# Token mixing, rotary paged window attention, output projection and low-rank adapters

A Trainium2 kernel in raw Bass, and a series of changes to it. Each change is traced through the code, then its result is given.

The kernel handles 128 sequences of 32 rows as 32 tiles; attention runs over 16 groups of 8 sequences, four couples of sequences per group. The Pool queue gathers 88 window blocks per group into `kvbuf`, with the parity `par` choosing one of two slots. The tensor engine transposes the keys into `psK` and the scalar engine copies them into `kT`, while the sync queue carries the values out to the DRAM scratch `d_val` and back, key by key, into `vnat`. For each couple the tensor engine forms scores in `psS`, the scalar and vector engines make the softmax, and the transposed probabilities pass through the two `psP` banks to the value product in `headsT`. Semaphores counted per couple, tile or group order the engines, and the Pool queue orders its own instructions with the chain `ch`.

## The inputs

The reference program's inputs, by name, type and shape:

~~~text
x: float32 [128, 32, 256]
itok_B_0_7: int32 [128]
itok_B_1_198: int32 [128]
itok_Bx257_0_4111: int32 [128, 257]
itok_B_37_3939: int32 [128]
itok_B_0_6: int32 [128]
L0_cond_weights: float32 [8, 32, 32]
L1_cond_weights: float32 [200, 32, 32]
L2_cond_Wq: float32 [256, 256]
L2_cond_Wk: float32 [128, 256]
L2_cond_Wv: float32 [128, 256]
L2_cond_Wo: float32 [256, 256]
L2_cond_q_norm_scale: float32 [32]
L2_cond_k_norm_scale: float32 [32]
L2_cond_k_blocks: float32 [4112, 4, 16, 32]
L2_cond_v_blocks: float32 [4112, 4, 16, 32]
L3_cond_W: float32 [256, 256]
L3_cond_A: float32 [8, 16, 256]
L3_cond_Bm: float32 [8, 256, 16]
L3_cond_scalings: float32 [8]
~~~

## The kernel

This version passes the check below. Parts that the changes do not touch are left out, as marked.

~~~python
from contextlib import ExitStack
import numpy as np
import concourse.bass as bass
from concourse import mybir
ALU = mybir.AluOpType
ACT = mybir.ActivationFunctionType
F32 = mybir.dt.float32
BF16 = mybir.dt.bfloat16
I32 = mybir.dt.int32
AX_X = mybir.AxisListType.X
P = 128
SEQS = 128
ROWS = 32
FEAT = 256
TILES = 32
PAIRS = TILES // 2
SPT = 4
HEADS, KVH, HD = 8, 4, 32
BLOCK = 16
BLKW = KVH * BLOCK * HD
NBLOCKS = 16 * 257
SLOTS = 257
WINDOW = 128
WB = 11
WS = WB
SPG = 8
GROUPS = SEQS // SPG
GR = SPG * WS
KEYS = WB * BLOCK
MAIN = 128
REST = KEYS - MAIN
DUO = 2 * KEYS + 16
P_AT = (0, KEYS + 16, DUO, DUO + KEYS + 16)
V_AT = (0, 64, 32, 96)
ENT = 3 * SEQS
FIRST_ENT = WINDOW // BLOCK
SKIP = 65536
ADAPTERS, RANK = 8, 16
UNITS = 4
COUPLES = SEQS // 2
CPG = SPG // 2
KV = 2 * KVH * HD
W_PARTS = (1024, 512, 512, 256, 256)
NEG = -1.0e30
EPS = 1e-6
MAGIC = 12582912.0
TWO_PI = 6.283185307179586
# ... lines 48 to 51 left out
    def __init__(self, engine, sem):
        self.engine, self.sem, self.base, self.n = engine, sem, 0, 0
    def mark(self, instruction):
        instruction.then_inc(self.sem, 1)
        self.n += 1
    def wait(self):
        self.engine.wait_ge(self.sem, self.base + self.n)
    def link(self, instruction):
        self.mark(instruction)
        self.wait()
    def start(self, base):
        self.base, self.n = base, 0
def spread(ap, axis, n):
    ap = ap.unsqueeze(axis)
    shape = list(ap.shape)
    shape[axis] = n
    return ap.broadcast_to(shape)
def drop(ap):
    return ap.rearrange("p o n -> p (o n)")
def wait_from(engine, sem, value):
    if isinstance(value, int) and value <= 0:
        return
    engine.wait_ge(sem, value)
def build(nc, x, subj, cond, table, lens, adapt, w0, w1, weights, qns, kns, kv, lsc, out):
    with ExitStack() as ctx:
        ctx.enter_context(nc.allow_non_contiguous_dma(reason="index columns and adapter factors"))
        def sb(name, shape, dt=F32):
            return ctx.enter_context(nc.sbuf_tensor(name, shape, dt))
        def sem(name):
            return ctx.enter_context(nc.semaphore(name))
        def dram(name, shape, dt=F32):
            return nc.dram_tensor(name, shape, dt).ap()
        d_mix = dram("mix_scratch", [2, SEQS, ROWS * ROWS])
        d_ent = dram("entry_scratch", [SEQS, 3])
        d_win = dram("window_scratch", [2, SEQS, WS], I32)
        d_row = dram("row_scratch", [SEQS, ROWS], I32)
        d_new = dram("new_scratch", [ENT * BLOCK, 2 * KVH * HD])
        xres = sb("xres", [P, TILES, FEAT])
        qtres = sb("qtres", [P, TILES, 256])
        kvbuf = sb("kvbuf", [P, 2, BLOCK * KV])
        r1 = sb("window", [P, 2 * BLOCK * KV])
        region = r1[:].rearrange("p (a n) -> p a n", a=2)
        rp = sb("rope", [P, TILES * 4 * HD])
        rope = rp[:].rearrange("p (t w d) -> p t w d", w=4, d=HD)
        ident = sb("ident", [P, P])
        work2 = sb("work2", [P, 3072])
        wts = sb("wts", [P, sum(W_PARTS)])
        w_at = [sum(W_PARTS[:k]) for k in range(len(W_PARTS))]
        wqkvT, woT, w3T, laT = (wts[:, a:a + n].rearrange("p (c n) -> p c n", c=2) for a, n in zip(w_at[:4], W_PARTS))
        lbT = wts[:, w_at[4]:]
        mixw = work2[:, 0:2048].rearrange("p (l t d) -> p l t d", l=2, t=TILES)
        bdmask = sb("bdmask", [P, SPT, ROWS])
        maskA = sb("maskA", [96, SEQS, ROWS], BF16)
        maskB = sb("maskB", [96, 2, WB, BLOCK], BF16)
        mask4 = sb("mask4", [96, 2, 2, P], BF16)
        admask = sb("admask", [P, SEQS])
        rowidx = sb("rowidx", [P, TILES], I32)
        winidx = sb("winidx", [GR, 2, GROUPS], I32)
        rowcol = sb("rowcol", [P, 2], I32)
        wincol = sb("wincol", [GR, 2, 2], I32)
        kT = r1[:, 0:2 * GR * BLOCK].rearrange("p (u t r) -> p u t r", u=2, t=BLOCK)
        vnat = r1[:, 2 * GR * BLOCK:2 * GR * BLOCK + 2 * SPG * 256].rearrange("p (u b h n) -> p u b h n", u=2, b=SPG, h=2)
        q1 = qtres[:].rearrange("p a n -> p (a n)")
        used = [0]
        def tmp(n, dt=F32):
            a = q1[:, used[0]:used[0] + n]
            used[0] += n
            return a if dt == F32 else a.bitcast(dt)
        eqall = tmp(WB * ENT)
        blk_bc = tmp(ENT)
        e_plus = tmp(ENT)
        v_upper = tmp(ENT)
        v_lower = tmp(ENT)
# ... lines 125 to 136 left out
        sc_bc = sb("sc_bc", [P, ADAPTERS])
        ns_bc = sb("ns_bc", [P, 2, HD])
        idf = sb("idf", [P, 24])
        rem_bc = sb("rem_bc", [P, SEQS])
# ... lines 141 to 169 left out
        sinb = r1[:, 1536:2048].rearrange("p (t j) -> p t j", j=16)
        mix_raw = r1[:, 2048:4096].rearrange("p (l n) -> p l n", l=2)
        wbd = sb("wbd", [P, 2, 2, SPT * ROWS])
        x1s = work2[:, 2048:2560].rearrange("p (j f) -> p j f", j=2)
# ... lines 174 to 182 left out
        prob = rp[:, 0:4 * DUO].rearrange("p (a n) -> p a n", a=2)
        probT = rp[:, 1536:1536 + 1536].rearrange("p (a n) -> p a n", a=2)
        qs = rp[:, 3456:3456 + 512].rearrange("p (a n) -> p a n", a=2)
        negm = sb("negm", [P, 2, KVH])
        sums = sb("sums", [P, 2, KVH])
        rinv = sb("rinv", [P, 2, KVH])
        e1 = early[:].rearrange("p a b n -> p (a b n)")
        oT = e1[:, 256:512].rearrange("p (u n) -> p u n", u=2)
# ... lines 191 to 193 left out
        psS = ctx.enter_context(nc.psum_tensor("score_banks", [P, KVH, 512], F32))
        psP = [ctx.enter_context(nc.psum_tensor(f"probT_bank{i}", [P, 512], F32)) for i in range(2)]
        psK = ctx.enter_context(nc.psum_tensor("keys_bank", [P, 512], F32))
        psZ = ctx.enter_context(nc.psum_tensor("out_bank", [P, 512], F32))
        psMix, psT, psQKV, psQT = [psS[:, 0], psS[:, 1]], [psS[:, 2], psS[:, 3]], psP, [psK, psZ]
        headsT = psP[1][:, 256:384]
        s = {n: sem(n) for n in (
            "ld_mix", "ld_idx", "ld_w", "ld_x", "ld_x_rest", "consts", "maskA", "mix_gather", "mix_store", "mix_load",
            "ent_out", "ent_bc", "win_out", "win_in", "row_out", "row_in", "ent_idx", "angles", "trig",
            "blk_in0", "blk_in1", "blk_st0", "blk_st1", "pool_chain", "dve_chain",
            "wbd", "l0", "x1", "l1", "x2", "xcopy", "xt", "xte", "qkv", "square", "sumsq", "root", "norm",
            "swap", "roped", "vcopy", "qt", "qte", "scat0", "scat1", "vrow", "w3_plus_one",
            "raw0", "raw1", "patched0", "patched1", "v_out0", "v_out1", "v_main0", "v_main1", "v_rest0", "v_rest1",
            "scores", "negmax", "expd", "rinv", "pt0", "pt1", "pte0", "pte1", "pv", "unit", "unite", "tile_in", "normed",
            "ote", "v_zero", "win_idx", "row_idx", "masks",
            "wo", "x3", "xa", "xam", "l3", "y", "out0", "out1")}
        s_scat = [s["scat0"], s["scat1"]]
        s_out = [s["out0"], s["out1"]]
        s_v_out = [s["v_out0"], s["v_out1"]]
        s_v_main, s_v_rest = [s["v_main0"], s["v_main1"]], [s["v_rest0"], s["v_rest1"]]
        s_raw, s_patched = [s["raw0"], s["raw1"]], [s["patched0"], s["patched1"]]
        s_blk_in, s_blk_st = [s["blk_in0"], s["blk_in1"]], [s["blk_st0"], s["blk_st1"]]
        N_IDX = 11
        X_FIRST = 8
        d_new_blocks = d_new.rearrange("(b s t) n -> s b (t n)", s=3, t=BLOCK)
        d_val = dram("value_scratch", [GROUPS, GR * BLOCK, KVH * HD])
        d_patched = d_new.rearrange("(e t) n -> e (t n)", t=BLOCK)
        kvflat = kv.rearrange("n t c -> n (t c)")
        def col(v):
            return v.rearrange("(b o) -> b o", o=1)
        def bcast(v, n):
            return v.partition_broadcast(n)
        block = ctx.enter_context(nc.Block())
        @block.sync
        def _(sp):
            sp.dma_start(mixi[:, 0:1], col(subj)).then_inc(s["ld_mix"], 16)
            sp.dma_start(mixi[:, 1:2], col(cond)).then_inc(s["ld_mix"], 16)
            il = s["ld_idx"]
# ... lines 232 to 264 left out
            for k in range(2):
                sp.dma_start(winidx[:, k, :], d_win[k].rearrange("(g b) i -> (b i) g", b=SPG)).then_inc(s["win_in"], 16)
            with sp.Fori(X_FIRST // 2, PAIRS) as i:
                sp.wait_ge(s["l0"], i * 2 - 1)
                sp.dma_start(xres[:, bass.ds(i * 2, 2), :], x_rows[:, bass.ds(i * 2, 2), :]).then_inc(s["ld_x_rest"], 16)
            def store(m, par):
                sp.wait_ge(s["y"], m + 1)
                sp.dma_start(out.rearrange("(t b) c f -> t (b c) f", b=SPT)[bass.ds(m, 1)].rearrange("t p f -> p (t f)"),
                             ys[:, par, :]).then_inc(s_out[par], 16)
            def values_out(grp, par):
                sp.wait_ge(s_raw[par], (grp - par) * 8 + 16)
                sp.wait_ge(s_patched[par], (grp - par) * 8 + 16)
                sp.dma_start(d_val[bass.ds(grp, 1)].rearrange("o (r t) n -> (o r) t n", t=BLOCK),
                             kvbuf[0:GR, par, :].rearrange("p (t k n) -> p k t n", t=BLOCK, k=2)[:, 1]
                             ).then_inc(s_v_out[par], 16)
            def values_in(grp, par, first):
                sp.wait_ge(s_v_out[par], (grp - par) * 8 + 16)
                if not first:
                    sp.wait_ge(s["pv"], grp * CPG - CPG)
                else:
                    sp.wait_ge(s["v_zero"], 1)
                keys = d_val[bass.ds(grp, 1)].rearrange("o (b k) n -> k (o b) n", b=SPG)
                sp.dma_start(vnat[:, par, :, 0, :], keys[0:MAIN]).then_inc(s_v_main[par], 16)
                for a in range(2):
                    sp.dma_start(vnat[64 * a:64 * a + REST, par, :, 1, 64 * a:64 * a + 64], keys[MAIN:KEYS, :, 64 * a:64 * a + 64]
                                 ).then_inc(s_v_rest[par], 16)
            def step(grp, par):
                values_out(grp, par)
                if not (isinstance(grp, int) and grp == 2):
                    store(grp * 2 - 5, 1)
                store(grp * 2 - 4, 0)
                values_in(grp, par, False)
            sp.wait_ge(s_blk_st[0], 16)
            sp.wait_ge(s_blk_st[1], 32)
            for grp in range(2):
                values_out(grp, grp)
                values_in(grp, grp, True)
            step(2, 0)
            step(3, 1)
            with sp.Fori(2, GROUPS // 2) as two:
                step(two * 2, 0)
                step(two * 2 + 1, 1)
# ... lines 307 to 311 left out
        def _(pool):
# ... lines 313 to 349 left out
            ch.link(g.tensor_copy(maskB[:, 1, REST // BLOCK:WB], maskB[:, 0, 0:MAIN // BLOCK]))
            g.memset(gates[:], 0.0).then_inc(s["masks"], 1)
            pool.wait_ge(s["ld_mix"], 32)
            for l, w in ((0, w0), (1, w1)):
# ... lines 354 to 356 left out
            def entry_gather(e):
                g.indirect_dma_start(region[:, (e + 1) % 2, :], None, kvflat,
                                     bass.IndirectOffsetOnAxis(ap=enti[:, e:e + 1], axis=0),
                                     bounds_check=NBLOCKS - 1, oob_is_err=False).then_inc(s_blk_in[(e + 1) % 2], 16)
            def gate():
                ch.wait()
                ch.mark(g.tensor_tensor(gates[0:1, 0:1], gates[0:1, 1:2], gates[0:1, 2:3], ALU.add))
            def mix_weights(n, j):
                wait_from(pool, s["l1"], n - 1)
                g.tensor_tensor(wbd[:, j].rearrange("p l (b d) -> p l b d", b=SPT),
                                spread(mixw[:, :, bass.ds(n, 1), :].rearrange("p l o d -> p l (o d)"), 2, SPT),
                                spread(bdmask[:], 1, 2), ALU.mult).then_inc(s["wbd"], 1)
            def swap(n, j):
                pool.wait_ge(s["norm"], n + 1)
                wait_from(pool,  s["roped"], n - 1)
                src = qn[:, j, :].rearrange("p (h u d) -> p h u d", u=2, d=16)
                dst = rs[:, j, :].rearrange("p (h u d) -> p h u d", u=2, d=16)
                for a, b, w in ((0, 8, 1), (8, 12, 3)):
                    ins = g.tensor_tensor(dst[:, a:b], src[:, a:b, ::-1, :],
                                          spread(drop(rope[:, bass.ds(n, 1), w, :]).rearrange("p (u d) -> p u d", u=2), 1, b - a),
                                          ALU.mult)
                ins.then_inc(s["swap"], 1)
            def scatter(n, j, first):
                if not first:
                    pool.wait_ge(s_scat[j], (n - j) * 8)
                ch.link(g.tensor_copy(rowcol[:, j:j + 1], rowidx[:, bass.ds(n, 1)]))
                pool.wait_ge(s["roped"], n + 1)
                pool.wait_ge(s["vrow"], n + 1)
                gate()
                g.indirect_dma_start(d_new, bass.IndirectOffsetOnAxis(ap=rowcol[:, j:j + 1], axis=0),
                                     stage[:, j, 256:512], None, bounds_check=ENT * BLOCK - 1, oob_is_err=False
                                     ).then_inc(s_scat[j], 16)
            def part2(i, first, weights):
                for j in range(2):
                    swap(i * 2 + j, j)
                if weights:
                    for j in range(2):
                        mix_weights(i * 2 + 6 + j, j)
                if first:
                    pool.wait_ge(s["row_in"], 16)
                    pool.wait_ge(s_blk_st[0], 16)
                    pool.wait_ge(s_blk_st[1], 32)
                for j in range(2):
                    scatter(i * 2 + j, j, first)
            def tile_in(m, par, first):
                if not first:
                    pool.wait_ge(s["scores"], m * 2 - 2)
                ch.mark(g.tensor_copy(mask4[:, par].rearrange("p q (s u t) -> p (q s) u t", s=2, u=2),
                                      spread(maskA[:, bass.ds(m * SPT, SPT), :], 2, 2)))
                ch.mark(g.tensor_copy(qs[:, par, :], qtres[:, bass.ds(m, 1), :].rearrange("p o n -> p (o n)")))
                ch.wait()
                g.tensor_tensor(gates[0:1, 3:4], gates[0:1, 1:2], gates[0:1, 2:3], ALU.add).then_inc(s["tile_in"], 1)
            def columns(grp, par):
                ch.link(g.tensor_copy(wincol[:, par, :], winidx[:, :, bass.ds(grp, 1)].rearrange("p k o -> p (k o)")))
                gate()
            def from_cache(grp, par):
                g.indirect_dma_start(kvbuf[0:GR, par, :], None, kvflat,
                                     bass.IndirectOffsetOnAxis(ap=wincol[:, par, 0:1], axis=0),
                                     bounds_check=NBLOCKS - 1, oob_is_err=False).then_inc(s_raw[par], 16)
            def from_patched(grp, par):
                pool.wait_ge(s_raw[par], (grp - par) * 8 + 16)
                gate()
                g.indirect_dma_start(kvbuf[0:GR, par, :], None, d_patched,
                                     bass.IndirectOffsetOnAxis(ap=wincol[:, par, 1:2], axis=0),
                                     bounds_check=ENT - 1, oob_is_err=False).then_inc(s_patched[par], 16)
            def fetch(grp, par):
                pool.wait_ge(s["unit"], grp * UNITS - UNITS)
                pool.wait_ge(s_v_out[par], (grp - par) * 8)
                columns(grp, par)
                from_cache(grp, par)
            ch.link(g.memset(kvbuf[0:GR].rearrange("p a n -> p (a n)"), 0.0))
            pool.wait_ge(s["mix_load"], 32)
            for j in range(2):
# ... lines 430 to 443 left out
            for grp in range(2):
                columns(grp, grp)
                from_cache(grp, grp)
            g.memset(vnat[:, :, :, 1, :], 0.0).then_inc(s["v_zero"], 1)
            part2(1, False, True)
            base = ch.base + ch.n
# ... lines 450 to 469 left out
            def part3(grp, par):
                tile_in(grp * 2 - 4, 0, False)
                fetch(grp, par)
                tile_in(grp * 2 - 3, 1, False)
                from_patched(grp, par)
# ... lines 475 to 485 left out
        def _(act):
            a = nc.scalar
            act.wait_ge(s["angles"], 1)
            a.activation(sinb, ang, ACT.Sin)
            a.activation(cosb, kq, ACT.Sin, bias=halfpi[:], scale=-1.0).then_inc(s["trig"], 1)
            def xT_out(n, j):
                act.wait_ge(s["xt"], n + 1)
                wait_from(act, s["qkv"], n - 1)
                a.copy(x2T[:, j].rearrange("p c n -> p (c n)"), psT[j][:, 0:256]).then_inc(s["xte"], 1)
            def keep_x(n, j):
                act.wait_ge(s["xte"], n + 1)
                a.copy(xres[:, bass.ds(n, 1), :].rearrange("p t f -> p (t f)"),
                       x2T[:, j].rearrange("p c n -> p (c n)")).then_inc(s["xcopy"], 1)
            def squares(n, j):
                act.wait_ge(s["qkv"], n + 1)
                wait_from(act, s["sumsq"], n - 1)
                a.activation(sq[:, j, :], psQKV[j][:, 0:384], ACT.Square).then_inc(s["square"], 1)
            def values(n, j):
                wait_from(act, s["vrow"], n - 1)
                a.copy(vnew[:, j, :], psQKV[j][:, 384:512]).then_inc(s["vcopy"], 1)
            def value_rows(n, j, i):
                act.wait_ge(s["vcopy"], n + 1)
                wait_from(act, s_scat[j], i * 16)
                a.copy(stage[:, j, 384:512], vnew[:, j, :]).then_inc(s["vrow"], 1)
            def root(n, j):
                act.wait_ge(s["sumsq"], n + 1)
                wait_from(act, s["norm"], n - 1)
                a.activation(sd[:, j, :], ss[:, j, :], ACT.Sqrt, bias=epsb[:], scale=1.0 / HD).then_inc(s["root"], 1)
            def qT_out(n, j):
                act.wait_ge(s["qt"], n + 1)
                a.copy(qtres[:, bass.ds(n, 1), :].rearrange("p o (b u t) -> p u (o b) t", u=2, b=SPT),
                       psQT[j][:, 0:256].rearrange("p (u b t) -> p u b t", u=2, b=SPT)).then_inc(s["qte"], 1)
# ... lines 518 to 539 left out
            part2(-2, True, False, False, False)
            part2(-1, True, True, False, False)
            part2(0, True, True, True, False)
            with act.Fori(1, PAIRS - 2) as i:
                part2(i, True, True, True, True)
            part2(PAIRS - 2, False, True, True, True)
            part2(PAIRS - 1, False, False, True, True)
            part2(PAIRS, False, False, False, True)
            def unit_out(grp, par, u):
                act.wait_ge(s["unit"], grp * UNITS + (u + 1))
                if not (isinstance(grp, int) and grp < 2):
                    act.wait_ge(s["scores"], grp * CPG - CPG)
                a.copy(kT[:, par, 4 * u:4 * u + 4, :].rearrange("p o r -> p (o r)"), psK[:, 0:4 * GR]).then_inc(s["unite"], 1)
            def exps(c, par, half):
                act.wait_ge(s["negmax"], c * 2 + (half + 1))
                if half == 0 and not (isinstance(c, int) and c < 2):
                    act.wait_ge(s["pt1"], c - 1)
                for h in (2 * half, 2 * half + 1):
                    ins = a.activation(prob[:, par, P_AT[h]:P_AT[h] + KEYS], psS[:, h, 0:KEYS], ACT.Exp, bias=negm[:, par, h:h + 1],
                                       accum_out=sums[:, par, h:h + 1])
                ins.then_inc(s["expd"], 1)
            def probT_out(c, par):
                act.wait_ge(s["pt0"], c + 1)
                if not (isinstance(c, int) and c < 2):
                    act.wait_ge(s["pv"], c - 1)
                a.copy(probT[:, par, 0:512], psP[0][:, :]).then_inc(s["pte0"], 1)
            def heads_out(c, par, m):
                act.wait_ge(s["pv"], c + 1)
                if par == 0:
                    wait_from(act, s["wo"], m)
                a.copy(oT[:, :, 64 * par:64 * par + 64].rearrange("p u (s t) -> p u s t", s=2),
                       headsT.rearrange("p (s u t) -> p u s t", s=2, u=2)).then_inc(s["ote"], 1)
            def y_out(m, par):
                act.wait_ge(s["l3"], m + 1)
                if not (isinstance(m, int) and m < 2):
                    act.wait_ge(s_out[par], (m - par) * 8)
                a.copy(ys[:, par, :], psZ[:, 0:256]).then_inc(s["y"], 1)
            def period(o, k):
                known = isinstance(o, int)
                c, m, par = o * 8 + k, o * 4 + k // 2, k % 2
                first, last = known and c == 0, known and c == COUPLES - 1
                group = o * 2 + k // CPG + 1
                units = k % CPG < 2 and not (known and group >= GROUPS)
                if par == 0 and not (known and m < 2):
                    y_out(m - 2, (k // 2) % 2)
                if not first:
                    heads_out(c - 1, 1 - par, m)
                if not last:
                    exps(c + 1, 1 - par, 0)
                if units:
                    unit_out(group, (k // CPG + 1) % 2, 2 * (k % CPG))
                if not last:
                    exps(c + 1, 1 - par, 1)
                probT_out(c, par)
                if units:
                    unit_out(group, (k // CPG + 1) % 2, 2 * (k % CPG) + 1)
            act.wait_ge(s_blk_st[0], 16)
            act.wait_ge(s_blk_st[1], 32)
            for u in range(UNITS):
                unit_out(0, 0, u)
# ... lines 600 to 612 left out
        def _(dve):
# ... lines 614 to 670 left out
            def add1(n, j):
                dve.wait_ge(s["l0"], n + 1)
                wait_from(dve, s["l1"], n - 1)
                v.tensor_tensor(x1s[:, j, :], xres[:, bass.ds(n, 1), :].rearrange("p o f -> p (o f)"),
                                psMix[j][:, 0:256], ALU.add).then_inc(s["x1"], 1)
            def add2(n, j):
                dve.wait_ge(s["l1"], n + 1)
                wait_from(dve, s["xt"], n - 1)
                v.tensor_tensor(x2s[:, j, :], x1s[:, j, :], psMix[j][:, 0:256], ALU.add).then_inc(s["x2"], 1)
            def sumsq(n, j):
                dve.wait_ge(s["square"], n + 1)
                wait_from(dve, s["root"], n - 1)
                v.tensor_reduce(ss[:, j, :], sq[:, j, :].rearrange("p (h d) -> p h d", d=HD), axis=AX_X,
                                op=ALU.add).then_inc(s["sumsq"], 1)
            def norm(n, j):
                dve.wait_ge(s["root"], n + 1)
                ch.link(v.reciprocal(ri[:, j, :], sd[:, j, :]))
                wait_from(dve, s["swap"], n - 1)
                v.tensor_tensor(qn[:, j, :].rearrange("p (h d) -> p h d", d=HD),
                                psQKV[j][:, 0:384].rearrange("p (h d) -> p h d", d=HD),
                                spread(ri[:, j, :], 2, HD), ALU.mult
                                ).then_inc(s["norm"], 1)
            def rotate(n, j):
                dve.wait_ge(s["norm"], n + 1)
                for a_, b_, w in ((0, 8, 0), (8, 12, 2)):
                    ch.mark(v.tensor_tensor(rc[:, j, 32 * a_:32 * b_].rearrange("p (h d) -> p h d", d=HD),
                                            qn[:, j, 32 * a_:32 * b_].rearrange("p (h d) -> p h d", d=HD),
                                            spread(drop(rope[:, bass.ds(n, 1), w, :]), 1, b_ - a_), ALU.mult))
            def finish(n, j, i):
                ch.wait()
                dve.wait_ge(s["swap"], n + 1)
                wait_from(dve, s["qt"], n - 1)
                wait_from(dve, s_scat[j], i * 16)
                v.tensor_tensor(stage[:, j, 0:384], rc[:, j, :], rs[:, j, :], ALU.add).then_inc(s["roped"], 1)
            def part2(i, s1, s2, s3):
                if s1:
# ... lines 707 to 762 left out
            T = lambda k: tok[:, k, :]
# ... lines 764 to 782 left out
            ch.mark(v.tensor_tensor(T(3), T(0), T(1), ALU.mult))
            ch.mark(v.tensor_tensor(T(5), T(2), T(4), ALU.add))
            ch.wait()
            v.scalar_tensor_tensor(out=rows_i[:], in0=T(3), scalar=-float(SKIP), in1=T(5), op0=ALU.mult,
                                   op1=ALU.add).then_inc(s["row_idx"], 1)
            link(v.tensor_scalar(junk[:, 0:WB], entf[:, 0:WB], 0.0, None, ALU.is_gt))
            link(v.tensor_scalar(junk[:, 16:16 + WB], entf[:, 0:WB], float(SKIP - 1), None, ALU.add))
            v.scalar_tensor_tensor(out=win_i[:, 0, 0:WB], in0=junk[:, 0:WB], scalar=float(SKIP), in1=blkw[:, 0:WB],
                                   op0=ALU.mult, op1=ALU.add).then_inc(s["win_idx"], 1)
            v.scalar_tensor_tensor(out=win_i[:, 1, 0:WB], in0=junk[:, 0:WB], scalar=-float(SKIP), in1=junk[:, 16:16 + WB],
                                   op0=ALU.mult, op1=ALU.add).then_inc(s["win_idx"], 1)
            part2(0, True, True, True)
            part2(1, True, True, True)
# ... lines 796 to 803 left out
            def maxes(c, par, half):
                dve.wait_ge(s["scores"], c + 1)
                v.tensor_reduce(negm[:, par, 2 * half:2 * half + 2], psS[:, 2 * half:2 * half + 2, 0:KEYS],
                                axis=AX_X, op=ALU.max, negate=True).then_inc(s["negmax"], 1)
            def normalise(c, par, half):
                dve.wait_ge(s["expd"], c * 2 + (half + 1))
                v.reciprocal(rinv[:, par, 2 * half:2 * half + 2], sums[:, par, 2 * half:2 * half + 2]).then_inc(s["rinv"], 1)
                dve.wait_ge(s["rinv"], c * 2 + (half + 1))
                for h in (2 * half, 2 * half + 1):
                    at = slice(P_AT[h], P_AT[h] + KEYS)
                    ins = v.tensor_scalar(prob[:, par, at], prob[:, par, at], rinv[:, par, h:h + 1], None, ALU.mult)
                ins.then_inc(s["normed"], 1)
            def probT_out(c, par):
                dve.wait_ge(s["pt1"], c + 1)
                if not (isinstance(c, int) and c < 2):
                    dve.wait_ge(s["pv"], c - 1)
                v.tensor_copy(probT[:, par, 512:768], psP[1][:, 0:256]).then_inc(s["pte1"], 1)
            def add3(m):
                dve.wait_ge(s["wo"], m + 1)
                v.tensor_tensor(x3T, xres[:, bass.ds(m, 1), :].rearrange("p o f -> p (o f)"), psZ[:, 0:256],
                                ALU.add).then_inc(s["x3"], 1)
            def adapt_in(m):
                dve.wait_ge(s["xa"], m + 1)
                v.tensor_tensor(xam.rearrange("p (b t) -> p b t", b=SPT),
                                psZ[:, 256:256 + P].rearrange("p (b t) -> p b t", b=SPT),
                                spread(admask[:, bass.ds(m * SPT, SPT)], 2, ROWS),
                                ALU.mult).then_inc(s["xam"], 1)
            def period(o, k):
                known = isinstance(o, int)
                c, m, par = o * 8 + k, o * 4 + k // 2, k % 2
                first, last = known and c == 0, known and c == COUPLES - 1
                if not last:
                    for half in range(2):
                        maxes(c + 1, 1 - par, half)
                if par == 1 and not (known and m < 1):
                    adapt_in(m - 1)
                probT_out(c, par)
                if not last:
                    normalise(c + 1, 1 - par, 0)
                if par == 0 and not (known and m < 1):
                    add3(m - 1)
                if not last:
                    normalise(c + 1, 1 - par, 1)
            dve.wait_ge(s["qte"], TILES)
# ... lines 848 to 864 left out
        def _(pe):
# ... lines 866 to 868 left out
            def mix0(n, j):
                pe.wait_ge(s["wbd"], n + 1)
                wait_from(pe, s["x2"], n - 1)
                t_.matmul(psMix[j][:, 0:256], wbd[:, j, 0, :],
                          xres[:, bass.ds(n, 1), :].rearrange("p o f -> p (o f)"), start=True, stop=True).then_inc(s["l0"], 1)
            def mix1(n, j):
                pe.wait_ge(s["x1"], n + 1)
                t_.matmul(psMix[j][:, 0:256], wbd[:, j, 1, :], x1s[:, j, :], start=True, stop=True
                          ).then_inc(s["l1"], 1)
            def xT(n, j):
                pe.wait_ge(s["x2"], n + 1)
                wait_from(pe, s["xte"], n - 1)
                for c in range(2):
                    ins = t_.transpose(psT[j][:, P * c:P * c + P], x2s[:, j, P * c:P * c + P], ident[:])
                ins.then_inc(s["xt"], 1)
            def qkv(n, j):
                pe.wait_ge(s["xte"], n + 1)
                wait_from(pe, s["norm"], n - 1)
                wait_from(pe, s["vcopy"], n - 1)
                for c in range(2):
                    ins = t_.matmul(psQKV[j][:, :], x2T[:, j, c, :], wqkvT[:, c, :], start=(c == 0), stop=(c == 1))
                ins.then_inc(s["qkv"], 1)
            def qT(n, j):
                pe.wait_ge(s["roped"], n + 1)
                wait_from(pe, s["qte"], n - 1)
                for u in range(2):
                    ins = t_.transpose(psQT[j][:, P * u:P * u + P], stage[:, j, P * u:P * u + P], ident[:])
                ins.then_inc(s["qt"], 1)
# ... lines 897 to 928 left out
            def unit(grp, par, u):
                wait_from(pe, s["unite"], grp * UNITS + u)
                if u == 0:
                    pe.wait_ge(s_raw[par], (grp - par) * 8 + 16)
                    pe.wait_ge(s_patched[par], (grp - par) * 8 + 16)
                for o in range(4):
                    ins = t_.transpose(psK[:, o * GR:(o + 1) * GR],
                                       kvbuf[0:GR, par, KV * (4 * u + o):KV * (4 * u + o) + P], ident[0:GR, 0:GR])
                ins.then_inc(s["unit"], 1)
            def scores(c, k, grp, m):
                wait_from(pe, s["expd"], c * 2)
                if k % 2 == 0:
                    pe.wait_ge(s["tile_in"], m + 1)
                if k % CPG == 0:
                    pe.wait_ge(s["unite"], grp * UNITS + UNITS)
                par, tile = (k // CPG) % 2, (k // 2) % 2
                for g_ in range(KVH):
                    t_.matmul(psS[:, g_, 0:KEYS], mask4[:, tile, k % 2, :], maskB[:, g_ % 2].rearrange("p o i -> p (o i)"),
                              start=True, stop=True, skip_group_check=True)
                def score(b, g_, n, w, blocks):
                    r = WS * (2 * (k % CPG) + b) + w
                    return t_.matmul(psS[64 * b:64 * b + 64, g_, n:n + BLOCK * blocks],
                                     qs[HD * g_:HD * g_ + HD, tile, P * (k % 2) + 64 * b:P * (k % 2) + 64 * b + 64],
                                     kT[HD * g_:HD * g_ + HD, par, :, r:r + blocks].rearrange("p t r -> p r t"),
                                     start=False, stop=True, skip_group_check=True)
                for b in range(2):
                    for g_ in (1, 3):
                        score(b, g_, 0, MAIN // BLOCK, REST // BLOCK)
                    for g_ in (0, 2):
                        score(b, g_, 0, 0, WB)
                    for g_ in (1, 3):
                        ins = score(b, g_, REST, 0, MAIN // BLOCK)
                ins.then_inc(s["scores"], 1)
            def probs_T(c, par):
                pe.wait_ge(s["normed"], c * 2 + 2)
                wait_from(pe, s["pte0"], c)
                for g_ in range(KVH):
                    ins = t_.transpose(psP[0][:, P * g_:P * g_ + P], prob[:, par, P_AT[g_] + (g_ % 2) * REST:P_AT[g_] + (g_ % 2) * REST + MAIN], ident[:])
                ins.then_inc(s["pt0"], 1)
                wait_from(pe, s["pte1"], c)
                wait_from(pe, s["ote"], c)
                for a in range(2):
                    ins = t_.transpose(psP[1][:, P * a:P * a + P], prob[:, par, DUO * a + MAIN:DUO * a + 2 * MAIN], ident[:])
                ins.then_inc(s["pt1"], 1)
            def values(c, k, grp):
                pe.wait_ge(s["pte0"], c + 1)
                pe.wait_ge(s["pte1"], c + 1)
                if k % CPG == 0:
                    pe.wait_ge(s_v_main[(k // CPG) % 2], (grp - (k // CPG) % 2) * 8 + 16)
                    pe.wait_ge(s_v_rest[(k // CPG) % 2], (grp - (k // CPG) % 2) * 16 + 32)
                wait_from(pe, s["ote"], c)
                for b in range(2):
                    for h in range(2):
                        for g_ in range(KVH):
                            at = (4 + g_ // 2 if h else g_) * P + 64 * b
                            ins = t_.matmul(headsT[HD * g_:HD * g_ + HD, 64 * b:64 * b + 64],
                                            vnat[:, (k // CPG) % 2, 2 * (k % CPG) + b, h, V_AT[g_]:V_AT[g_] + HD],
                                            probT[:, k % 2, at:at + 64],
                                            start=(h == 0), stop=(h == 1), skip_group_check=True)
                ins.then_inc(s["pv"], 1)
            def project(m):
                pe.wait_ge(s["ote"], m * 2 + 2)
                wait_from(pe, s["y"], m)
                for f in range(2):
                    for u in range(2):
                        ins = t_.matmul(psZ[:, P * f:P * f + P], woT[:, u, P * f:P * f + P], oT[:, u, :],
                                        start=(u == 0), stop=(u == 1))
                ins.then_inc(s["wo"], 1)
            def adapter(m):
                pe.wait_ge(s["x3"], m + 1)
                for f in range(2):
                    ins = t_.matmul(psZ[:, 256:256 + P], laT[:, f, :], x3T[:, P * f:P * f + P], start=(f == 0), stop=(f == 1))
                ins.then_inc(s["xa"], 1)
            def final(m):
                pe.wait_ge(s["xam"], m + 1)
                for f in range(2):
                    t_.matmul(psZ[:, 0:256], x3T[:, P * f:P * f + P], w3T[:, f, :], start=(f == 0), stop=False)
                t_.matmul(psZ[:, 0:256], xam, lbT, start=False, stop=True).then_inc(s["l3"], 1)
            def period(o, k):
                known = isinstance(o, int)
                c, m, par = o * 8 + k, o * 4 + k // 2, k % 2
                first, last = known and c == 0, known and c == COUPLES - 1
                group = o * 2 + k // CPG + 1
                units = k % CPG < 2 and not (known and group >= GROUPS)
                if not last:
                    scores(c + 1, (k + 1) % 8, o * 2 + (k + 1) // CPG, o * 4 + (k + 1) // 2)
# ... lines 1015 to 1042 left out
def kernel(**inputs):
# ... lines 1044 to 1049 left out
    def halves(w):
        return w.reshape(w.shape[0], 2, P).transpose(2, 1, 0).reshape(P, -1)
# ... lines 1052 to 1067 left out
    for name, a in given.items():
        a = _np.ascontiguousarray(a)
        arrays[f"in_{name}"] = a
        args.append(nc.dram_tensor(f"in_{name}", a.shape, _mybir.dt.from_np(a.dtype), kind="ExternalInput").ap())
    out = nc.dram_tensor("out", (SEQS, ROWS, FEAT), _mybir.dt.float32, kind="ExternalOutput").ap()
# ... lines 1073 to 1076 left out
~~~

## The check

Each version is built for the chip and then run in the instruction-level simulator with its race detector on. The run must end, and the outputs must be finite and agree with the reference within bounds. A version can fail by a data race (a PSUM bank conflict among them), a semaphore race, a deadlock, NaN or inf, wrong values, a read of memory that it has not written, or a refusal by the build. The simulator fills memory that was never written with NaN and refuses most reads of bytes that still belong to an earlier tile.

## Change 1, to the kernel above

~~~diff
--- before.py
+++ after.py
@@ -203,20 +203,19 @@
             "blk_in0", "blk_in1", "blk_st0", "blk_st1", "pool_chain", "dve_chain",
             "wbd", "l0", "x1", "l1", "x2", "xcopy", "xt", "xte", "qkv", "square", "sumsq", "root", "norm",
             "swap", "roped", "vcopy", "qt", "qte", "scat0", "scat1", "vrow", "w3_plus_one",
-            "raw0", "raw1", "patched0", "patched1", "v_out0", "v_out1", "v_main0", "v_main1", "v_rest0", "v_rest1",
+            "raw0", "raw1", "patched0", "patched1", "v_out0", "v_out1", "v_in0", "v_in1",
             "scores", "negmax", "expd", "rinv", "pt0", "pt1", "pte0", "pte1", "pv", "unit", "unite", "tile_in", "normed",
             "ote", "v_zero", "win_idx", "row_idx", "masks",
             "wo", "x3", "xa", "xam", "l3", "y", "out0", "out1")}
         s_scat = [s["scat0"], s["scat1"]]
         s_out = [s["out0"], s["out1"]]
-        s_v_out = [s["v_out0"], s["v_out1"]]
-        s_v_main, s_v_rest = [s["v_main0"], s["v_main1"]], [s["v_rest0"], s["v_rest1"]]
+        s_v_out, s_v_in = [s["v_out0"], s["v_out1"]], [s["v_in0"], s["v_in1"]]
         s_raw, s_patched = [s["raw0"], s["raw1"]], [s["patched0"], s["patched1"]]
         s_blk_in, s_blk_st = [s["blk_in0"], s["blk_in1"]], [s["blk_st0"], s["blk_st1"]]
         N_IDX = 11
         X_FIRST = 8
         d_new_blocks = d_new.rearrange("(b s t) n -> s b (t n)", s=3, t=BLOCK)
-        d_val = dram("value_scratch", [GROUPS, GR * BLOCK, KVH * HD])
+        d_val = dram("value_scratch", [2, GR * BLOCK, KVH * HD])
         d_patched = d_new.rearrange("(e t) n -> e (t n)", t=BLOCK)
         kvflat = kv.rearrange("n t c -> n (t c)")
         def col(v):
@@ -274,7 +273,9 @@
             def values_out(grp, par):
                 sp.wait_ge(s_raw[par], (grp - par) * 8 + 16)
                 sp.wait_ge(s_patched[par], (grp - par) * 8 + 16)
-                sp.dma_start(d_val[bass.ds(grp, 1)].rearrange("o (r t) n -> (o r) t n", t=BLOCK),
+                if not (isinstance(grp, int) and grp < 2):
+                    sp.wait_ge(s_v_in[par], (grp - par) * 24)
+                sp.dma_start(d_val[par].rearrange("(r t) n -> r t n", t=BLOCK),
                              kvbuf[0:GR, par, :].rearrange("p (t k n) -> p k t n", t=BLOCK, k=2)[:, 1]
                              ).then_inc(s_v_out[par], 16)
             def values_in(grp, par, first):
@@ -283,11 +284,11 @@
                     sp.wait_ge(s["pv"], grp * CPG - CPG)
                 else:
                     sp.wait_ge(s["v_zero"], 1)
-                keys = d_val[bass.ds(grp, 1)].rearrange("o (b k) n -> k (o b) n", b=SPG)
-                sp.dma_start(vnat[:, par, :, 0, :], keys[0:MAIN]).then_inc(s_v_main[par], 16)
+                keys = d_val[par].rearrange("(b k) n -> k b n", b=SPG)
+                sp.dma_start(vnat[:, par, :, 0, :], keys[0:MAIN]).then_inc(s_v_in[par], 16)
                 for a in range(2):
                     sp.dma_start(vnat[64 * a:64 * a + REST, par, :, 1, 64 * a:64 * a + 64], keys[MAIN:KEYS, :, 64 * a:64 * a + 64]
-                                 ).then_inc(s_v_rest[par], 16)
+                                 ).then_inc(s_v_in[par], 16)
             def step(grp, par):
                 values_out(grp, par)
                 if not (isinstance(grp, int) and grp == 2):
@@ -405,7 +406,7 @@
                                       spread(maskA[:, bass.ds(m * SPT, SPT), :], 2, 2)))
                 ch.mark(g.tensor_copy(qs[:, par, :], qtres[:, bass.ds(m, 1), :].rearrange("p o n -> p (o n)")))
                 ch.wait()
-                g.tensor_tensor(gates[0:1, 3:4], gates[0:1, 1:2], gates[0:1, 2:3], ALU.add).then_inc(s["tile_in"], 1)
+                g.tensor_tensor(gates[0:1, 0:1], gates[0:1, 1:2], gates[0:1, 2:3], ALU.add).then_inc(s["tile_in"], 1)
             def columns(grp, par):
                 ch.link(g.tensor_copy(wincol[:, par, :], winidx[:, :, bass.ds(grp, 1)].rearrange("p k o -> p (k o)")))
                 gate()
@@ -974,8 +975,7 @@
                 pe.wait_ge(s["pte0"], c + 1)
                 pe.wait_ge(s["pte1"], c + 1)
                 if k % CPG == 0:
-                    pe.wait_ge(s_v_main[(k // CPG) % 2], (grp - (k // CPG) % 2) * 8 + 16)
-                    pe.wait_ge(s_v_rest[(k // CPG) % 2], (grp - (k // CPG) % 2) * 16 + 32)
+                    pe.wait_ge(s_v_in[(k // CPG) % 2], (grp - (k // CPG) % 2) * 24 + 48)
                 wait_from(pe, s["ote"], c)
                 for b in range(2):
                     for h in range(2):
~~~

The change shrinks `d_val` to one slot per parity, merges the `s_v_main` and `s_v_rest` semaphores into `s_v_in`, adds a wait on it in `values_out`, and moves the write in `tile_in` to `gates[0:1, 0:1]`. Two things are to be checked: whether `values_out` overwrites `d_val[par]` only after all three earlier loads finish, and whether the `tile_in` and `gate` writes to that element are ordered.

`values_in` issues one load of `keys[0:MAIN]` and two of the remaining keys, and each adds 16 to `s_v_in[par]`: 48 per group. The (grp - par)/2 earlier groups of that parity give (grp - par) * 24, the count that `values_out` awaits, 48 at group 2. The loads of `grp` itself are issued after this store, so the count needs all three loads of every earlier group. This place holds.

`gate` and `tile_in` both write `gates[0:1, 0:1]`. `gate` waits on the chain `ch`, but the write in `tile_in` ends in `.then_inc(s["tile_in"], 1)` and adds nothing to that chain. In `part3`, `tile_in(grp * 2 - 3, 1, False)` is followed by `from_patched(grp, par)`, whose `s_raw[par]` wait concerns a gather issued earlier, in `fetch`. Its `gate()` then waits for the same chain count that `tile_in` met before writing. No completion wait orders the second write after the first, which is a data race. Both store the same sum, so a chip would not be harmed; the race detector's rule is broken.

Verdict: it fails with a data race.

Result: the version failed with a data race.

~~~text
RaceCondition: Single-core race (core 0)
WRITE(gates) without proper synchronization with prior op WRITE(gates) which is Pool instruction #277, but this WRITE is only synchronized with Pool instructions through #276.
Prior Instruction I-745 :  PL TensorTensor wait:S[pool_chain]>=R[Pool_tmp_742] out=[dt.float32@gates_set:[[4, 1], [1, 1]]] in=[dt.float32@gates_set+1:[[4, 1], [1, 1]], dt.float32@gates_set+2:[[4, 1], [1, 1]]] op=AluOpType.add  update:S[tile_in]++1
Current Instruction I-750 :  PL TensorTensor wait:S[pool_chain]>=R[Pool_tmp_742] out=[dt.float32@gates_set:[[4, 1], [1, 1]]] in=[dt.float32@gates_set+1:[[4, 1], [1, 1]], dt.float32@gates_set+2:[[4, 1], [1, 1]]] op=AluOpType.add  update:S[pool_chain]++1
~~~

## Change 2, to the kernel above

~~~diff
--- before.py
+++ after.py
@@ -216,7 +216,7 @@
         N_IDX = 11
         X_FIRST = 8
         d_new_blocks = d_new.rearrange("(b s t) n -> s b (t n)", s=3, t=BLOCK)
-        d_val = dram("value_scratch", [GROUPS, GR * BLOCK, KVH * HD])
+        d_val = dram("value_scratch", [2, GR * BLOCK, KVH * HD])
         d_patched = d_new.rearrange("(e t) n -> e (t n)", t=BLOCK)
         kvflat = kv.rearrange("n t c -> n (t c)")
         def col(v):
@@ -274,7 +274,10 @@
             def values_out(grp, par):
                 sp.wait_ge(s_raw[par], (grp - par) * 8 + 16)
                 sp.wait_ge(s_patched[par], (grp - par) * 8 + 16)
-                sp.dma_start(d_val[bass.ds(grp, 1)].rearrange("o (r t) n -> (o r) t n", t=BLOCK),
+                if not (isinstance(grp, int) and grp < 2):
+                    sp.wait_ge(s_v_main[par], (grp - par) * 8)
+                    sp.wait_ge(s_v_rest[par], (grp - par) * 16)
+                sp.dma_start(d_val[par].rearrange("(r t) n -> r t n", t=BLOCK),
                              kvbuf[0:GR, par, :].rearrange("p (t k n) -> p k t n", t=BLOCK, k=2)[:, 1]
                              ).then_inc(s_v_out[par], 16)
             def values_in(grp, par, first):
@@ -283,7 +286,7 @@
                     sp.wait_ge(s["pv"], grp * CPG - CPG)
                 else:
                     sp.wait_ge(s["v_zero"], 1)
-                keys = d_val[bass.ds(grp, 1)].rearrange("o (b k) n -> k (o b) n", b=SPG)
+                keys = d_val[par].rearrange("(b k) n -> k b n", b=SPG)
                 sp.dma_start(vnat[:, par, :, 0, :], keys[0:MAIN]).then_inc(s_v_main[par], 16)
                 for a in range(2):
                     sp.dma_start(vnat[64 * a:64 * a + REST, par, :, 1, 64 * a:64 * a + 64], keys[MAIN:KEYS, :, 64 * a:64 * a + 64]
@@ -405,7 +408,7 @@
                                       spread(maskA[:, bass.ds(m * SPT, SPT), :], 2, 2)))
                 ch.mark(g.tensor_copy(qs[:, par, :], qtres[:, bass.ds(m, 1), :].rearrange("p o n -> p (o n)")))
                 ch.wait()
-                g.tensor_tensor(gates[0:1, 3:4], gates[0:1, 1:2], gates[0:1, 2:3], ALU.add).then_inc(s["tile_in"], 1)
+                g.tensor_tensor(gates[0:1, 0:1], gates[0:1, 1:2], gates[0:1, 2:3], ALU.add).then_inc(s["tile_in"], 1)
             def columns(grp, par):
                 ch.link(g.tensor_copy(wincol[:, par, :], winidx[:, :, bass.ds(grp, 1)].rearrange("p k o -> p (k o)")))
                 gate()
~~~

The change shrinks `d_val` to one slot per parity, makes `values_out` wait on `s_v_main` and `s_v_rest` from the third group on, and moves the write in `tile_in` to `gates[0:1, 0:1]`. Two things are to be checked: whether the `tile_in` and `gate` writes to that element are ordered, and whether those waits cover every load of group `grp - 2` from `d_val[par]`.

`gate` calls `ch.wait()`, writes `gates[0:1, 0:1]` and marks that write. `tile_in` marks its two copies, calls `ch.wait()`, and writes the same element with `.then_inc(s["tile_in"], 1)`, which leaves the chain's `self.n` unchanged. In `part3`, `tile_in(grp * 2 - 3, 1, False)` is followed by `from_patched(grp, par)`. Its wait on `s_raw[par]` concerns the gather that `fetch` issued earlier, and its `gate()` waits for the very count that `tile_in` had already seen. Two Pool writes to one element have no completion wait between them, which is a data race. The two sums are identical, so a chip would keep the right value; only the detector's rule is broken.

Each group raises `s_v_main[par]` by 16 and `s_v_rest[par]` by 2 * 16 = 32. The (grp - par)/2 earlier groups of that parity give (grp - par) * 8 and (grp - par) * 16, the awaited counts: 16 and 32 at group 2. They cover all three loads from `d_val[par]`, so the version fails on `gates` alone.

Verdict: it fails with a data race.

Result: the version failed with a data race.

~~~text
RaceCondition: Single-core race (core 0)
WRITE(gates) without proper synchronization with prior op WRITE(gates) which is Pool instruction #277, but this WRITE is only synchronized with Pool instructions through #276.
Prior Instruction I-749 :  PL TensorTensor wait:S[pool_chain]>=R[Pool_tmp_746] out=[dt.float32@gates_set:[[4, 1], [1, 1]]] in=[dt.float32@gates_set+1:[[4, 1], [1, 1]], dt.float32@gates_set+2:[[4, 1], [1, 1]]] op=AluOpType.add  update:S[tile_in]++1
Current Instruction I-754 :  PL TensorTensor wait:S[pool_chain]>=R[Pool_tmp_746] out=[dt.float32@gates_set:[[4, 1], [1, 1]]] in=[dt.float32@gates_set+1:[[4, 1], [1, 1]], dt.float32@gates_set+2:[[4, 1], [1, 1]]] op=AluOpType.add  update:S[pool_chain]++1
~~~

## Change 3, to the kernel above

~~~diff
--- before.py
+++ after.py
@@ -109,7 +109,7 @@
         winidx = sb("winidx", [GR, 2, GROUPS], I32)
         rowcol = sb("rowcol", [P, 2], I32)
         wincol = sb("wincol", [GR, 2, 2], I32)
-        kT = r1[:, 0:2 * GR * BLOCK].rearrange("p (u t r) -> p u t r", u=2, t=BLOCK)
+        kT = r1[:, 0:2 * GR * BLOCK].rearrange("p (u r t) -> p u r t", u=2, t=BLOCK)
         vnat = r1[:, 2 * GR * BLOCK:2 * GR * BLOCK + 2 * SPG * 256].rearrange("p (u b h n) -> p u b h n", u=2, b=SPG, h=2)
         q1 = qtres[:].rearrange("p a n -> p (a n)")
         used = [0]
@@ -549,7 +549,8 @@
                 act.wait_ge(s["unit"], grp * UNITS + (u + 1))
                 if not (isinstance(grp, int) and grp < 2):
                     act.wait_ge(s["scores"], grp * CPG - CPG)
-                a.copy(kT[:, par, 4 * u:4 * u + 4, :].rearrange("p o r -> p (o r)"), psK[:, 0:4 * GR]).then_inc(s["unite"], 1)
+                a.copy(kT[:, par, :, 4 * u:4 * u + 4].rearrange("p r o -> p o r"),
+                       psK[:, 0:4 * GR].rearrange("p (o r) -> p o r", o=4)).then_inc(s["unite"], 1)
             def exps(c, par, half):
                 act.wait_ge(s["negmax"], c * 2 + (half + 1))
                 if half == 0 and not (isinstance(c, int) and c < 2):
@@ -559,10 +560,10 @@
                                        accum_out=sums[:, par, h:h + 1])
                 ins.then_inc(s["expd"], 1)
             def probT_out(c, par):
-                act.wait_ge(s["pt0"], c + 1)
+                act.wait_ge(s["pt1"], c + 1)
                 if not (isinstance(c, int) and c < 2):
                     act.wait_ge(s["pv"], c - 1)
-                a.copy(probT[:, par, 0:512], psP[0][:, :]).then_inc(s["pte0"], 1)
+                a.copy(probT[:, par, 512:768], psP[1][:, 0:256]).then_inc(s["pte1"], 1)
             def heads_out(c, par, m):
                 act.wait_ge(s["pv"], c + 1)
                 if par == 0:
@@ -814,10 +815,10 @@
                     ins = v.tensor_scalar(prob[:, par, at], prob[:, par, at], rinv[:, par, h:h + 1], None, ALU.mult)
                 ins.then_inc(s["normed"], 1)
             def probT_out(c, par):
-                dve.wait_ge(s["pt1"], c + 1)
+                dve.wait_ge(s["pt0"], c + 1)
                 if not (isinstance(c, int) and c < 2):
                     dve.wait_ge(s["pv"], c - 1)
-                v.tensor_copy(probT[:, par, 512:768], psP[1][:, 0:256]).then_inc(s["pte1"], 1)
+                v.tensor_copy(probT[:, par, 0:512], psP[0][:, :]).then_inc(s["pte0"], 1)
             def add3(m):
                 dve.wait_ge(s["wo"], m + 1)
                 v.tensor_tensor(x3T, xres[:, bass.ds(m, 1), :].rearrange("p o f -> p (o f)"), psZ[:, 0:256],
@@ -949,7 +950,7 @@
                     r = WS * (2 * (k % CPG) + b) + w
                     return t_.matmul(psS[64 * b:64 * b + 64, g_, n:n + BLOCK * blocks],
                                      qs[HD * g_:HD * g_ + HD, tile, P * (k % 2) + 64 * b:P * (k % 2) + 64 * b + 64],
-                                     kT[HD * g_:HD * g_ + HD, par, :, r:r + blocks].rearrange("p t r -> p r t"),
+                                     kT[HD * g_:HD * g_ + HD, par, r:r + blocks, :],
                                      start=False, stop=True, skip_group_check=True)
                 for b in range(2):
                     for g_ in (1, 3):
~~~

The change stores `kT` with the token index innermost, and swaps the `probT_out` copies so that the scalar engine empties `psP[1]` and the vector engine `psP[0]`. Two things are to be checked: whether `score` reads each key where `unit_out` now puts it, and whether `pt0`, `pte0`, `pt1` and `pte1` still order every access to their banks, `headsT` included.

`unit` puts token 4u + o of all 88 rows into `psK[:, o * GR:(o + 1) * GR]`. `unit_out` views that as (o, r) and writes `kT[:, par, :, 4 * u:4 * u + 4]`, so row r, token t lands at column 16r + t of its slot. `score` reads `par, r:r + blocks, :`, blocks outer and tokens inner, the order of the `BLOCK * blocks` score columns. A slot remains the same 1408 columns, so the `scores` and `unite` waits guard the same bytes.

`pt0` and `pte0` still belong to `psP[0]`, `pt1` and `pte1` to `psP[1]`. `probs_T` rewrites a bank once its `pte` count is c; each copy waits for c + 1 on its `pt`, and for `pv` at c - 1 before reusing `probT`. `values` writes `headsT` after both `pte` counts reach c + 1, `heads_out` reads it after `pv`, and `probs_T` awaits `ote` at c before rewriting `psP[1]`.

Between `pt0` and `pt1` the tensor engine waits only for `pte1` and `ote` at c. The scalar engine gives both before its `probT_out(c, par)`, so its later wait closes no circle.

Verdict: it passes the check.

Result: the version passed the check.

## Change 4, to the kernel above

~~~diff
--- before.py
+++ after.py
@@ -203,20 +203,19 @@
             "blk_in0", "blk_in1", "blk_st0", "blk_st1", "pool_chain", "dve_chain",
             "wbd", "l0", "x1", "l1", "x2", "xcopy", "xt", "xte", "qkv", "square", "sumsq", "root", "norm",
             "swap", "roped", "vcopy", "qt", "qte", "scat0", "scat1", "vrow", "w3_plus_one",
-            "raw0", "raw1", "patched0", "patched1", "v_out0", "v_out1", "v_main0", "v_main1", "v_rest0", "v_rest1",
+            "raw0", "raw1", "patched0", "patched1", "v_out0", "v_out1", "v_in0", "v_in1",
             "scores", "negmax", "expd", "rinv", "pt0", "pt1", "pte0", "pte1", "pv", "unit", "unite", "tile_in", "normed",
             "ote", "v_zero", "win_idx", "row_idx", "masks",
             "wo", "x3", "xa", "xam", "l3", "y", "out0", "out1")}
         s_scat = [s["scat0"], s["scat1"]]
         s_out = [s["out0"], s["out1"]]
-        s_v_out = [s["v_out0"], s["v_out1"]]
-        s_v_main, s_v_rest = [s["v_main0"], s["v_main1"]], [s["v_rest0"], s["v_rest1"]]
+        s_v_out, s_v_in = [s["v_out0"], s["v_out1"]], [s["v_in0"], s["v_in1"]]
         s_raw, s_patched = [s["raw0"], s["raw1"]], [s["patched0"], s["patched1"]]
         s_blk_in, s_blk_st = [s["blk_in0"], s["blk_in1"]], [s["blk_st0"], s["blk_st1"]]
         N_IDX = 11
         X_FIRST = 8
         d_new_blocks = d_new.rearrange("(b s t) n -> s b (t n)", s=3, t=BLOCK)
-        d_val = dram("value_scratch", [GROUPS, GR * BLOCK, KVH * HD])
+        d_val = dram("value_scratch", [2, GR * BLOCK, KVH * HD])
         d_patched = d_new.rearrange("(e t) n -> e (t n)", t=BLOCK)
         kvflat = kv.rearrange("n t c -> n (t c)")
         def col(v):
@@ -274,7 +273,7 @@
             def values_out(grp, par):
                 sp.wait_ge(s_raw[par], (grp - par) * 8 + 16)
                 sp.wait_ge(s_patched[par], (grp - par) * 8 + 16)
-                sp.dma_start(d_val[bass.ds(grp, 1)].rearrange("o (r t) n -> (o r) t n", t=BLOCK),
+                sp.dma_start(d_val[par].rearrange("(r t) n -> r t n", t=BLOCK),
                              kvbuf[0:GR, par, :].rearrange("p (t k n) -> p k t n", t=BLOCK, k=2)[:, 1]
                              ).then_inc(s_v_out[par], 16)
             def values_in(grp, par, first):
@@ -283,11 +282,11 @@
                     sp.wait_ge(s["pv"], grp * CPG - CPG)
                 else:
                     sp.wait_ge(s["v_zero"], 1)
-                keys = d_val[bass.ds(grp, 1)].rearrange("o (b k) n -> k (o b) n", b=SPG)
-                sp.dma_start(vnat[:, par, :, 0, :], keys[0:MAIN]).then_inc(s_v_main[par], 16)
+                keys = d_val[par].rearrange("(b k) n -> k b n", b=SPG)
+                sp.dma_start(vnat[:, par, :, 0, :], keys[0:MAIN]).then_inc(s_v_in[par], 16)
                 for a in range(2):
                     sp.dma_start(vnat[64 * a:64 * a + REST, par, :, 1, 64 * a:64 * a + 64], keys[MAIN:KEYS, :, 64 * a:64 * a + 64]
-                                 ).then_inc(s_v_rest[par], 16)
+                                 ).then_inc(s_v_in[par], 16)
             def step(grp, par):
                 values_out(grp, par)
                 if not (isinstance(grp, int) and grp == 2):
@@ -405,7 +404,7 @@
                                       spread(maskA[:, bass.ds(m * SPT, SPT), :], 2, 2)))
                 ch.mark(g.tensor_copy(qs[:, par, :], qtres[:, bass.ds(m, 1), :].rearrange("p o n -> p (o n)")))
                 ch.wait()
-                g.tensor_tensor(gates[0:1, 3:4], gates[0:1, 1:2], gates[0:1, 2:3], ALU.add).then_inc(s["tile_in"], 1)
+                g.tensor_tensor(gates[0:1, 0:1], gates[0:1, 1:2], gates[0:1, 2:3], ALU.add).then_inc(s["tile_in"], 1)
             def columns(grp, par):
                 ch.link(g.tensor_copy(wincol[:, par, :], winidx[:, :, bass.ds(grp, 1)].rearrange("p k o -> p (k o)")))
                 gate()
@@ -974,8 +973,7 @@
                 pe.wait_ge(s["pte0"], c + 1)
                 pe.wait_ge(s["pte1"], c + 1)
                 if k % CPG == 0:
-                    pe.wait_ge(s_v_main[(k // CPG) % 2], (grp - (k // CPG) % 2) * 8 + 16)
-                    pe.wait_ge(s_v_rest[(k // CPG) % 2], (grp - (k // CPG) % 2) * 16 + 32)
+                    pe.wait_ge(s_v_in[(k // CPG) % 2], (grp - (k // CPG) % 2) * 24 + 48)
                 wait_from(pe, s["ote"], c)
                 for b in range(2):
                     for h in range(2):
~~~

The change shrinks `d_val` to one slot per parity, merges `s_v_main` and `s_v_rest` into `s_v_in`, and moves the write in `tile_in` to `gates[0:1, 0:1]`. Two things are to be checked: whether the `s_v_in` count awaited in `values` implies that all three loads have landed, and whether the loads of group `grp - 2` finish reading `d_val[par]` before `values_out` rewrites it.

`values_in` adds 16 to `s_v_in[par]` for each of three loads, 48 per group, and `values` awaits `(grp - (k // CPG) % 2) * 24 + 48`: every earlier group of that parity plus its own 48. The next loads of that parity wait for `pv` at 4 * grp + 4, after all four couples of `grp`, so they cannot fill the count. The first place holds.

The three loads of group 0 read `d_val[0]`. `step(2, 0)` begins with `values_out(2, 0)`, which waits for `s_raw[0]` and `s_patched[0]` at 32, both counts of gathers into `kvbuf`. No sync wait up to that store names `s_v_in[0]`, and the `pv` wait in `values_in` follows it. The Trainium skill's DMA page says that nothing orders DMAs across the 16 engines but a completion semaphore. The store may rewrite rows still being read, a data race on `d_val`.

`tile_in` and `gate` also share `gates[0:1, 0:1]` without a chain mark between.

Verdict: it fails with a data race.

Result: the version failed with a data race.

~~~text
RaceCondition: Single-core race (core 0)
WRITE(value_scratch) without proper synchronization with prior op READ(value_scratch) that updates v_in0 to 16, but this WRITE only waited on v_in0 >= 0. Both are SDMA packets (numbered per (queue, engine) ring, over the whole run, in the order their producers registered them): prior is packets on HWDGE queue of SP (qSPDynamicHW) engines 0,1,2,3,4,5,6,7,8,9,10,11,12,13,14,15 (#41 on engine 0); current is packets on HWDGE queue of SP (qSPDynamicHW) engines 0,1,2,3,4,5,6,7,8,9,10 (#48 on engine 0): the two DMAs spray these bytes over their engines differently (or the simulator does not know whic [cut]
[cut]
~~~

## Change 5, to the kernel above

~~~diff
--- before.py
+++ after.py
@@ -216,7 +216,7 @@
         N_IDX = 11
         X_FIRST = 8
         d_new_blocks = d_new.rearrange("(b s t) n -> s b (t n)", s=3, t=BLOCK)
-        d_val = dram("value_scratch", [GROUPS, GR * BLOCK, KVH * HD])
+        d_val = dram("value_scratch", [2, GR * BLOCK, KVH * HD])
         d_patched = d_new.rearrange("(e t) n -> e (t n)", t=BLOCK)
         kvflat = kv.rearrange("n t c -> n (t c)")
         def col(v):
@@ -274,7 +274,7 @@
             def values_out(grp, par):
                 sp.wait_ge(s_raw[par], (grp - par) * 8 + 16)
                 sp.wait_ge(s_patched[par], (grp - par) * 8 + 16)
-                sp.dma_start(d_val[bass.ds(grp, 1)].rearrange("o (r t) n -> (o r) t n", t=BLOCK),
+                sp.dma_start(d_val[par].rearrange("(r t) n -> r t n", t=BLOCK),
                              kvbuf[0:GR, par, :].rearrange("p (t k n) -> p k t n", t=BLOCK, k=2)[:, 1]
                              ).then_inc(s_v_out[par], 16)
             def values_in(grp, par, first):
@@ -283,7 +283,7 @@
                     sp.wait_ge(s["pv"], grp * CPG - CPG)
                 else:
                     sp.wait_ge(s["v_zero"], 1)
-                keys = d_val[bass.ds(grp, 1)].rearrange("o (b k) n -> k (o b) n", b=SPG)
+                keys = d_val[par].rearrange("(b k) n -> k b n", b=SPG)
                 sp.dma_start(vnat[:, par, :, 0, :], keys[0:MAIN]).then_inc(s_v_main[par], 16)
                 for a in range(2):
                     sp.dma_start(vnat[64 * a:64 * a + REST, par, :, 1, 64 * a:64 * a + 64], keys[MAIN:KEYS, :, 64 * a:64 * a + 64]
~~~

The change shrinks `d_val` from one slot per group to one per parity, so that `values_out` and `values_in` address `d_val[par]`. Two things are to be checked: whether the waits before the store in `values_out` imply that the loads of group `grp - 2` have finished reading that slot, and whether the `s_v_out` wait in `values_in` ensures that the loads read the current group's rows.

`values_in(0, 0, True)` issues three loads from `d_val[0]`: keys 0 to 127 counted on `s_v_main[0]`, the other 48 keys in two loads on `s_v_rest[0]`. `step(2, 0)` then begins with `values_out(2, 0)`, which rewrites all 1408 rows of that slot. Its two waits ask for 32 on `s_raw[0]` and on `s_patched[0]`, and both count gathers into `kvbuf`. `fetch` puts `unit` and `s_v_out[par]` before such gathers, and neither counts a load into `vnat`. The sync queue's first `pv` wait stands in `values_in(2, 0, False)`, after the store.

The loads were issued earlier on the same queue, but the Trainium skill's DMA page states that nothing orders DMAs across the 16 engines short of a completion semaphore. The store of group 2 may overtake a load of group 0, which is a data race on `d_val`.

`values_in` waits for `s_v_out[par]` at `(grp - par) * 8 + 16`, the full 16 of every store of that parity through `grp`. The loads therefore start on the current rows; those rows are not held until they finish.

Verdict: it fails with a data race.

Result: the version failed with a data race.

~~~text
RaceCondition: Single-core race (core 0)
WRITE(value_scratch) without proper synchronization with prior op READ(value_scratch) that updates v_main0 to 16, but this WRITE only waited on v_main0 >= 0. Both are SDMA packets (numbered per (queue, engine) ring, over the whole run, in the order their producers registered them): prior is packets on HWDGE queue of SP (qSPDynamicHW) engines 0,1,2,3,4,5,6,7,8,9,10,11,12,13,14,15 (#41 on engine 0); current is packets on HWDGE queue of SP (qSPDynamicHW) engines 0,1,2,3,4,5,6,7,8,9,10 (#48 on engine 0): the two DMAs spray these bytes over their engines differently (or the simulator does not know  [cut]
[cut]
~~~
